# A change to a kernel

A Trainium2 kernel in raw Bass. Each change is traced through the code before it is run; then its result is given, and at the end why.

## The inputs

From the reference program:

~~~python
kernel_name = 'mk_adaln_ffn_d2_seqx_r8_6ee376'
~~~

The reference program's inputs, by name, type and shape:

~~~text
x: float32 [32, 128, 128]
fside_BxS_0: float32 [32, 128]
cond_1024: float32 [32, 128]
L0_cond_coeffs: float32 [3, 3, 3]
L0_ffn_Wg: float32 [128, 8]
L0_ffn_bg: float32 [8]
L0_ffn_W1: float32 [8, 128, 256]
L0_ffn_b1: float32 [8, 256]
L0_ffn_W2: float32 [8, 256, 128]
L0_ffn_b2: float32 [8, 128]
L1_cond_Wx: float32 [128, 128]
L1_cond_Wh: float32 [128, 128]
L1_cond_b: float32 [128]
L1_ffn_ln_scale: float32 [128]
L1_ffn_ln_bias: float32 [128]
L1_ffn_gate_w: float32 [8, 128]
L1_ffn_Wg: float32 [8, 128, 256]
L1_ffn_Wu: float32 [8, 128, 256]
L1_ffn_Wd: float32 [8, 256, 128]
L1_ffn_sWg: float32 [128, 256]
L1_ffn_sWu: float32 [128, 256]
L1_ffn_sWd: float32 [256, 128]
~~~

## The kernel

This version passes the check below. Parts that the changes do not touch are left out, as marked.

~~~python
from contextlib import ExitStack
import concourse.bass as bass
from concourse import mybir
ALU = mybir.AluOpType
ACT = mybir.ActivationFunctionType
F32 = mybir.dt.float32
F32R = mybir.dt.float32r
I32 = mybir.dt.int32
U32 = mybir.dt.uint32
AX_X = mybir.AxisListType.X
P = 128
B, T, D = 32, 128, 128
E, HID, TOPK = 8, 256, 2
NC = HID // P
STEPS = 16
BLK = STEPS * B
TOK = T * B
NB = TOK // BLK
NT = BLK // P
# ... lines 20 to 29 left out
ALL_SLOTS, FULL_SLOTS = TOPK * TOK // P + E - 1, (32, 40)
assert all(full <= TOPK * blocks * BLK // P - (E - 1) for full, blocks in zip(FULL_SLOTS, (GROUPS[CUT][-1] + 1, SPLIT)))
SLOTS = tuple(n for full in FULL_SLOTS for n in (full, ALL_SLOTS - full))
SEGMENTS = E, 2 * E, E, 2 * E
DONE = tuple(TOPK * blocks * BLK // P + E - 1 for blocks in (GROUPS[CUT][-1] + 1, SPLIT))
FIRST_SLOT = tuple(part * FULL_SLOTS[layer] for layer in range(2) for part in range(2))
SHARED_SLOTS = NT
# ... lines 37 to 41 left out
ROW = D + 2
PAD_ROWS = E * REGION
PAD_DEST = 1.0e6
ROWS_RING, OUT_RING, OUT_MARKS = 18, 24, 12
AHEAD, ACT_LAG, DOWN_LAG = (4, 3), 2, (4, 3)
STATE_RING, SILU_RING, ACT_RING, WEIGHT_RING, WEIGHTS_AHEAD = (6, 4), 3, (8, 4), 3, 2
DEPTH = 3
CONSTS = {}
for _name, _size in (("ident", P), ("tri", P), ("ones", P), ("center", P), ("ramp", E), ("region", E), ("ids", TOK // P * TOPK),
                     ("dest", max(LAYER_SLOTS)), ("full", TOK // P), ("whole", TOK // P), ("upto", 4 * E * E), ("slot", max(WIDE)), ("power", NT), ("pad", ROW)):
    CONSTS[_name] = slice(sum(s.stop - s.start for s in CONSTS.values()),
                          sum(s.stop - s.start for s in CONSTS.values()) + _size)
CONST_COLS = CONSTS["pad"].stop
ROWS_AT, COPY_ROWS_AT, RANKS_AT, LAST_RANKS_AT = 0, (1, 2), 1, 15
PAIR_AT, SILU_AT, DOWN_AT = (((2, 3), (5, 6)), ((8, 9), (11, 12))), (4, 10), ((13, 14), (15, 15))
LOGIT1_AT, ROUTER_TANH_AT = (4, 7), 12
TURN_X1_AT, COPY_X1_AT, XP_AT = 10, 11, (13, 14)
FILL = [{s: 2 for s in range(STEPS) if s not in (TURN_X1_AT, *XP_AT)}, {1: 2}, {1: 2}] + (NB - 4) * [{}] + [{1: 2, 10: 2}]
GAP_FILL = 20
VAR_STEP = 4
ONE_AT = {0: (1,), 1: (4,)}, {0: (2, 3), 2: (5,), 3: (6,), 4: (7,)}
def scatter_step(m):
# ... lines 64 to 70 stand in the diff
    return n if n < 2 else n - n % 2
def rows_at(q):
    first = q + AHEAD[1] - SHARED_SLOTS
    rows = range(first if q >= SHARED_SLOTS else 0, first + 1) if q >= SHARED_SLOTS - 1 else ()
    return [r for r in rows if r < LAYER_SLOTS[1]]
FIRST_X1_AT, FIRST_TURN_AT = 66, ALL_SLOTS + 2
HELD_ROWS = ALL_SLOTS // ROWS_RING * ROWS_RING + -(-BLK // ROW)
SUM_FROM = 60
HALF_SUMS = -(-(ALL_SLOTS - SUM_FROM) // 4) * 4
FIRST_OUT = 2
def sums_until(n):
    return n + 1 + min(n + 1, HALF_SUMS // 4)
LAST_STD_BEHIND = 3
def b_use(n):
    return 2 * n
def step_col(s):
    return (s % 4) * P + (s // 4) * B
def ring_uses(place, size, count):
    return (count - place + size - 1) // size
def earlier(layer, place, size):
    return ring_uses(place, size, LAYER_SLOTS[0]) if layer else 0
def group_of(n):
    return next((g, blocks.index(n)) for g, blocks in enumerate(GROUPS) if n in blocks)
# ... lines 94 to 97 left out
class Chain:
    def __init__(self, eng, sem):
        self.eng, self.sem, self.n = eng, sem, 0
    def __call__(self, ins):
        self.n += 1
        ins.then_inc(self.sem, 1)
        self.eng.wait_ge(self.sem, self.n)
def constant_tables():
# ... lines 106 to 114 left out
    c[:, CONSTS["ids"]] = t // NT * BLK + p * NT + t % NT + k * TOK
# ... lines 116 to 123 left out
def build(nc, consts, x, fside_BxS_0, cond_1024, L0_cond_coeffs, L0_ffn_Wg, L0_ffn_bg, L0_ffn_W1, L0_ffn_b1,
# ... lines 125 to 127 left out
    results = [nc.dram_tensor(f"results{k}", (TOPK * TOK + LAYER_SLOTS[k] * P, D), F32, kind="Internal").ap() for k in range(2)]
    with ExitStack() as ctx:
        def sb(name, shape, dt=F32):
            return ctx.enter_context(nc.sbuf_tensor(name, shape, dt))
        def sem(name):
            return ctx.enter_context(nc.semaphore(name))
        def by_layer(name):
            return [sem(f"{name}{k}") for k in range(2)]
        def by_part(name):
            return [sem(f"{name}{k}") for k in range(4)]
# ... lines 138 to 149 left out
        banks = ctx.enter_context(nc.psum_tensor("banks", [P, 8, BLK], F32))
# ... lines 151 to 164 left out
        count_ps = banks[:, 0, 0:E], bank_c[:, 2 * P:2 * P + E], turned_ps[:, RANKS_ROW % 2, 2 * P:2 * P + E]
        def rank_ps(layer, n):
            return bank_b if layer == 0 else turned_ps[:, RANKS_ROW % 2, :] if n == NB - 1 else bank_c
        first_w = sb("first_w", [P, 3 * NT * TOPK * ROW + 7 * BLK])
# ... lines 169 to 182 left out
        hT, base = sb("hT", [P, (NB + 1) * BLK]), sb("base", [P, NB, BLK])
        parts_buf = sb("parts", [P, NB * TOPK * BLK])
        parts = parts_buf.rearrange("p (n k t) -> p n k t", n=NB, k=TOPK)
        sfac_buf, xT, hrow0 = carve(parts_buf, (3, BLK), (2, BLK), (2, GT, TOPK, ROW))
        sfac = sfac_buf[0:96, :, :]
        stream = sb("stream", [P, 3 * BLK])
        x1T, zt, z = (stream[:, k * BLK:(k + 1) * BLK] for k in range(3))
        hrow1, silu_out, gated, work = carve(first_w, (3, NT, TOPK, ROW), (2, BLK), (2, BLK), (1, 3 * BLK))
# ... lines 191 to 206 left out
        before = [sb(f"before{q}", [P, NT, E]) for q in range(2)]
# ... lines 208 to 211 left out
        rows = [next(carve(buf, (ROWS_RING, ROW))) for buf in (hT[:, BLK:], wgu)]
# ... lines 213 to 219 left out
        (consts_in, params_in, cond_in, w1_in, w2_in, bias_in, wgu_in, wd_in, shared_in, small_in, rnn_w_in,
         parts0_in, y_out) = [
            sem(s) for s in ("consts_in", "params_in", "cond_in", "w1_in", "w2_in", "bias_in", "wgu_in", "wd_in", "shared_in",
                             "small_in", "rnn_w_in", "parts0_in", "y_out")]
        x_in = [sem(f"x_in{n}") for n in range(NB)]
        (cleared, sfac_ready, params_turned, pcol_copied, pcol_ready, gate1_ready, gate1_taken) = [
            sem(s) for s in ("cleared", "sfac_ready", "params_turned", "pcol_copied", "pcol_ready", "gate1_ready", "gate1_taken")]
        (x_turned, x_copied, poly_ready, poly_taken, z_ready, z_turned, z_copied, logits_ready) = [
            sem(s) for s in ("x_turned", "x_copied", "poly_ready", "poly_taken", "z_ready", "z_turned", "z_copied", "logits_ready")]
        rank_ready, rank_taken = by_layer("rank_ready"), by_layer("rank_taken")
        d_ready, th_ready, chosen_ready, gates_ready, pos_ready = [
            by_layer(s) for s in ("d_ready", "th_ready", "chosen_ready", "gates_ready", "pos_ready")]
        ends_ready, table_ready, pads_done = [by_part(s) for s in ("ends_ready", "table_ready", "pads_done")]
        sums_ready, most_counted, most_taken, counted = [sem(s) for s in ("sums_ready", "most_counted", "most_taken", "counted")]
        count_taken = sem("count_taken")
        scattered = [[[sem(f"scattered{k}{q}{pick}") for pick in range(TOPK)] for q in range(2 + k)] for k in range(2)]
        (x1_ready, x1_turned, x1_copied, rnn_ready, h_done, b_ready, b_free, var_ready, rstd_ready) = [
            sem(s) for s in ("x1_ready", "x1_turned", "x1_copied", "rnn_ready", "h_done", "b_ready", "b_free", "var_ready", "rstd_ready")]
        (pair_ready, silu_done, prod_done, down1_done, base_done, wgu_cast, wgu_split, high_ready, slot_silu) = [
            sem(s) for s in ("pair_ready", "silu_done", "prod_done", "down1_done", "base_done", "wgu_cast", "wgu_split", "high_ready", "slot_silu")]
        weight_ready, act_turned, act_copied = sem("weight_ready"), sem("act_turned"), sem("act_copied")
        turned, state_ready, up_ready, slot_act, result_ready, y_ready = [
            by_layer(s) for s in ("turned", "state_ready", "up_ready", "slot_act", "result_ready", "y_ready")]
        one_added, summed, half_added = sem("one_added"), sem("summed"), sem("half_added")
        rows_in = [sem(f"rows_in{s}") for s in range(ROWS_RING)]
        results_out = [sem(f"results_out{s}") for s in range(OUT_MARKS)]
        parts1_in = [sem(f"parts1_in{n}") for n in range(NB)]
        dve_chain, scatter_go = sem("dve_chain"), sem("scatter_go")
        def next_blocks(g):
            return GROUPS[g + 1] if g + 1 < NG else ()
        def hcols(n, off=0, size=BLK):
            return bass.ds((n + 1) * BLK + off, size)
        def counted_after(layer, n):
            return layer and {SPLIT - 1: 1, NB - 1: 2}.get(n)
        def table_values(eng, d, at, count, most):
            return nc.values_load_multi_w_load_instructions(
                tables[d][0:1, bass.ds(at, count)], engines=[eng.engine], min_val=0, max_val=most,
                skip_runtime_bounds_check_because="the vector engine clamped the table's values")[1]
        def shared(w, part, c):
            return w[:, part * HID + c * P:part * HID + (c + 1) * P]
        x_quarters = x.rearrange("b (n q r) d -> q b n (r d)", n=NB, q=4)
        y_quarters = out.rearrange("b (n q r) d -> q b n (r d)", n=NB, q=4)
        result_rows = [r[0:TOPK * TOK, :].rearrange("(k n p r) d -> n p k (r d)", k=TOPK, n=NB, r=NT) for r in results]
        block = ctx.enter_context(nc.Block())
        @block.sync
        def _(sp):
            def load_x(first, blocks):
                for q in range(4):
                    sp.dma_start(base[q * B:(q + 1) * B, first:first + blocks, :], x_quarters[q][:, first:first + blocks, :]).then_inc(
                        x_in[first], 16)
            def finish_regions(d):
                sp.wait_ge(ends_ready[d], 1)
                for row in table_values(sp, d, PADS_AT_COL[d], E, PAD_ROWS - P):
                    sp.dma_start(regions[d // 2][bass.ds(row, P), :], const["pad"]).then_inc(pads_done[d], 16)
            def slot_rows(d, middle=lambda: None):
                layer, start = d // 2, FIRST_SLOT[d]
                sp.wait_ge(table_ready[d], 1)
                for j in range(SLOTS[d]):
                    if j % READ == 0:
                        first_rows = table_values(sp, d, ROWS_AT_COL[d] + j, READ, PAD_ROWS)
                    if j == 0:
                        sent_until = (CUT + 1, NG, SPLIT, NB)[d]
                        for q, sent in enumerate(scattered[layer]):
                            for pick in range(TOPK):
                                sp.wait_ge(sent[pick], 16 * tiles_on(layer, q, sent_until))
                        if d % 2:
                            sp.wait_ge(pads_done[d], 16 * (E + 1))
                    r = start + j
                    if r >= ROWS_RING:
                        sp.wait_ge(y_ready[layer], layer * SHARED_SLOTS + r - ROWS_RING + 1)
                    s = r % ROWS_RING
                    sp.dma_start(rows[layer][:, s, :], regions[layer][bass.ds(first_rows[j % READ], P), :]).then_inc(rows_in[s], 16)
                    if j == PADS_AT[layer]:
                        middle()
            def results_landed(layer, count):
# ... lines 295 to 301 stand in the diff
                    sp.dma_start(w2.rearrange("p (e c d) -> p e c d", c=NC, d=D)[:, :, c, :],
                                  L0_ffn_W2[:, c * P:(c + 1) * P, :].rearrange("e h d -> h e d")).then_inc(w2_in, 16)
                sp.dma_start(b2, L0_ffn_b2.rearrange("e d -> (e d)").partition_broadcast(P)).then_inc(bias_in, 16)
                sp.dma_start(sw_raw[:, 0:HID], L1_ffn_sWg).then_inc(shared_in, 16)
                sp.dma_start(sw_raw[:, HID:2 * HID], L1_ffn_sWu).then_inc(shared_in, 16)
                sp.dma_start(sw_raw[:, 2 * HID:].rearrange("p (c d) -> p c d", c=NC), L1_ffn_sWd.rearrange("(c h) d -> h c d", c=NC)).then_inc(shared_in, 16)
                wgu_v = wgu.rearrange("p (e g h) -> p e g h", e=E, g=2)
                sp.dma_start(wgu_v[:, :, 0, :], L1_ffn_Wg.rearrange("e d h -> d e h")).then_inc(wgu_in, 16)
                sp.dma_start(wgu_v[:, :, 1, :], L1_ffn_Wu.rearrange("e d h -> d e h")).then_inc(wgu_in, 16)
                for c in range(NC):
                    sp.dma_start(wd.rearrange("p (e c d) -> p e c d", c=NC, d=D)[:, :, c, :],
                                  L1_ffn_Wd[:, c * P:(c + 1) * P, :].rearrange("e h d -> h e d")).then_inc(wd_in, 16)
                sp.dma_start(wx[:, :], L1_cond_Wx).then_inc(rnn_w_in, 16)
                sp.dma_start(wh[:, :], L1_cond_Wh).then_inc(rnn_w_in, 16)
            sp.dma_start(const_sb[:, :], consts).then_inc(consts_in, 16)
            sp.dma_start(xpow[B:, :], fside_BxS_0.unsqueeze(0).to_broadcast([2, B, D])).then_inc(cond_in, 16)
            load_x(0, 1)
            sp.wait_ge(cleared, 1)
            sp.dma_start(prow[ROW_H0:ROW_H0 + B, :], cond_1024).then_inc(params_in, 16)
            sp.dma_start(prow[ROW_GATE:ROW_GATE + E, :], L1_ffn_gate_w).then_inc(params_in, 16)
            for row, v in ((ROW_LNS, L1_ffn_ln_scale), (ROW_LNB, L1_ffn_ln_bias), (ROW_CB, L1_cond_b)):
                sp.dma_start(prow[row:row + 1, :], v.rearrange("(o d) -> o d", o=1)).then_inc(params_in, 16)
# ... lines 324 to 335 left out
            for n in range(NB):
# ... lines 337 to 342 left out
                sp.dma_start(parts[:, n, :, :], result_rows[0][n]).then_inc(parts0_in, 16)
# ... lines 344 to 349 left out
            for n in range(FIRST_OUT):
                sp.wait_ge(summed, sums_until(n))
                for q in range(4):
                    sp.dma_start(y_quarters[q][:, n, :], base[q * B:(q + 1) * B, n, :]).then_inc(y_out, 16)
# ... lines 354 to 356 left out
            for n in range(FIRST_OUT, NB):
                sp.wait_ge(summed, sums_until(n))
                for q in (2, 3):
                    sp.dma_start(y_quarters[q][:, n, :], base[q * B:(q + 1) * B, n, :]).then_inc(y_out, 16)
            sp.wait_ge(y_out, NB * 4 * 16)
        @block.gpsimd
        def _(pool):
# ... lines 364 to 399 left out
            def send_result(layer, r):
# ... lines 401 to 403 left out
                pool.wait_ge(y_ready[layer], layer * SHARED_SLOTS + r + 1)
# ... lines 405 to 420 left out
            for r in range(LAYER_SLOTS[1]):
                for i, at in enumerate(SCATTER_AT):
# ... lines 423 to 428 left out
        def _(act):
# ... lines 430 to 438 left out
            def copy_z(n):
# ... lines 440 to 446 left out
                for k in range(TOPK):
                    ins = nc.scalar.copy(hrow0[:, g % 2, part * NT:(part + 1) * NT, k, 0:D], src)
                ins.then_inc(z_copied, 1)
            def router_tanh(layer, n):
                act.wait_ge(d_ready[layer], n + 1)
                part = slice(0, tiles_of(layer, n))
                nc.scalar.activation(rt["th"][:, part, :], rt["d"][:, part, :], ACT.Tanh,
                                     scale=0.5 / (TEMP if layer == 0 else 1.0)).then_inc(th_ready[layer], 1)
            def cast_wgu(e):
                cols_e = slice(e * 2 * HID, (e + 1) * 2 * HID)
# ... lines 457 to 462 left out
            def gelu(j, e):
# ... lines 464 to 466 left out
                for c in range(NC):
                    chunk = slice(c * P, (c + 1) * P)
                    ins = nc.scalar.activation(act_col[0][:, j % ACT_RING[0], chunk], up_of(j)[:, chunk], ACT.Gelu,
                                               bias=pcol[:, bass.ds(e * NC + ROW_B1 + c, 1)])
                ins.then_inc(slot_act[0], 1)
            def copy_act(q):
                act.wait_ge(act_turned, q - SHARED_SLOTS + 1)
# ... lines 474 to 476 left out
            def slots0():
                count = LAYER_SLOTS[0]
                for j in range(AHEAD[0]):
                    copy_turned0(j)
                for j in range(count):
# ... lines 482 to 486 left out
                    if j + AHEAD[0] < count:
                        copy_turned0(j + AHEAD[0])
# ... lines 489 to 497 left out
            def copy_rows(n, p, k):
# ... lines 499 to 503 left out
                ins = nc.scalar.copy(hrow1[:, n % 3, :, k, 0:D], bank_b.rearrange("p (t d) -> p t d", t=NT))
                if k == TOPK - 1:
                    ins.then_inc(b_free, 1)
# ... lines 507 to 512 left out
            def stream_body(i, p):
                post, ahead = i > 0, i + 1 < NB
                for s in range(STEPS):
# ... lines 516 to 523 left out
                    if ahead and s == COPY_X1_AT:
# ... lines 525 to 528 left out
            def round_turned(r):
# ... lines 530 to 532 left out
                if r >= STATE_RING[1]:
                    act.wait_ge(up_ready[1], SHARED_SLOTS + r - STATE_RING[1] + 1)
# ... lines 535 to 540 left out
            def slots1():
                last, lag, count = NB - 1, ACT_LAG, SHARED_SLOTS + LAYER_SLOTS[1]
                for k in range(TOPK):
                    copy_rows(last, last % 2, k)
                for q in range(count):
# ... lines 546 to 548 left out
                    if q >= SHARED_SLOTS + lag:
                        copy_act(q - lag)
                    for r in rows_at(q):
                        round_turned(r)
                    if q == POST_AT["two"]:
# ... lines 554 to 588 left out
            for n in range(FIRST_OUT, NB):
                act.wait_ge(summed, sums_until(n))
                for q in (0, 1):
                    act.dma_start(y_quarters[q][:, n, :], base[q * B:(q + 1) * B, n, :]).then_inc(y_out, 16)
        @block.vector
        def _(dve):
# ... lines 595 to 612 left out
            def condition(n):
# ... lines 614 to 620 left out
                dve.tensor_tensor(zt, p1, zt, ALU.add).then_inc(poly_taken, 1)
# ... lines 622 to 626 left out
                dve.tensor_tensor(z, p0, zt, ALU.add).then_inc(z_ready, 1)
# ... lines 628 to 633 left out
            def logits0(g):
                dve.wait_ge(logits_ready, GROUPS[g][-1] + 1)
                tiles = tiles_of(0, g)
                link(dve.tensor_tensor(rt["logit"][:, 0:tiles, :], logit_ps[:, 0:tiles * E].rearrange("p (t e) -> p t e", e=E),
                                       per_expert(gate_b0, tiles), ALU.add))
            def variance1(n, p):
                dve.wait_ge(b_free, b_use(n) + 1)
                for t in range(NT):
                    ins = dve.bn_stats(stats[:, t, :], hrow1[:, n % 3, t, 0, 0:D])
                link(ins)
                for t in range(NT):
                    ins = dve.bn_aggr(moments[:, t, :], stats[:, t, :])
                link(ins)
                dve.tensor_scalar(var[:, :], moments[:, :, 1:2].squeeze(2), LN_EPS, None, ALU.add).then_inc(var_ready, 1)
            def logits1(n):
# ... lines 649 to 659 left out
                link(dve.tensor_tensor(logit, logit, per_expert(gate_b1, NT), ALU.add))
            def choose_one(layer, n):
# ... lines 662 to 669 left out
                link(dve.scalar_tensor_tensor(out=d2, in0=one1, scalar=NEG, in1=d, op0=ALU.mult, op1=ALU.add))
                dve.tensor_reduce(m2, d2, AX_X, ALU.max).then_inc(d_ready[layer], 1)
                dve.wait_ge(d_ready[layer], n + 1)
            def choose_two(layer, n):
# ... lines 674 to 680 left out
                if layer == 0:
                    dve.tensor_tensor(mask[:, 0:tiles, :], one1, two, ALU.add).then_inc(chosen_ready[0], 1)
                else:
                    link(dve.tensor_tensor(mask[:, 0:tiles, :], one1, two, ALU.add))
                    now, after = before[n % 2], before[1 - n % 2]
                    for t in range(NT - 1):
                        link(dve.tensor_tensor(now[:, t + 1, :], now[:, t, :], mask[:, t, :], ALU.add))
                    dve.tensor_tensor(after[:, 0, :], now[:, NT - 1, :], mask[:, NT - 1, :], ALU.add).then_inc(chosen_ready[1], 1)
# ... lines 689 to 692 left out
            def gate_values(layer, n):
                tiles = tiles_of(layer, n)
                th, num, den, e = (rt[k][:, 0:tiles, :] for k in ("th", "num", "den", "e"))
                e2 = rt["e"][:, 0:tiles, E:E + 1].squeeze(2)
                dve.wait_ge(th_ready[layer], n + 1)
                link(dve.tensor_scalar(den, th, -1.0, 1.0, ALU.mult, ALU.add))
                dve.reciprocal(den, den)
                link(dve.tensor_scalar(num, th, 1.0, None, ALU.add))
                link(dve.tensor_tensor(e, num, den, ALU.mult))
                dve.tensor_scalar(rs["top"][:, 0:tiles], e2, 1.0, None, ALU.add)
                link(dve.tensor_reduce(rs["sum"][:, 0:tiles], rt["e"][:, 0:tiles, 0:E], AX_X, ALU.add))
                link(dve.scalar_tensor_tensor(out=rs["den"][:, 0:tiles], in0=rs["sum"][:, 0:tiles], scalar=(EPS0, EPS1)[layer],
                                              in1=rs["top"][:, 0:tiles], op0=ALU.mult, op1=ALU.add))
                link(dve.reciprocal(rs["inv"][:, 0:tiles], rs["den"][:, 0:tiles]))
            def gate_rows(layer, n, q):
                tiles = tiles_of(layer, n)
                e2, hrow = rt["e"][:, 0:tiles, E:E + 1].squeeze(2), hrows[layer][:, q, :, :, :]
                ring = 2 + layer
                if n >= ring:
                    for pick in range(TOPK):
                        dve.wait_ge(scattered[layer][q][pick], 16 * tiles_on(layer, q, n))
                dve.tensor_copy(hrow[:, 0:tiles, 0, D:D + 1].squeeze(2), rs["inv"][:, 0:tiles])
                if layer:
                    dve.tensor_copy(hrow[:, 0:tiles, :, D + 1:D + 2].squeeze(3), ids[:, n, :, :])
                dve.tensor_tensor(hrow[:, 0:tiles, 1, D:D + 1].squeeze(2), e2, rs["inv"][:, 0:tiles], ALU.mult).then_inc(gates_ready[layer], 1)
                dve.wait_ge(gates_ready[layer], n + 1)
            def gates(layer, n, q):
                gate_values(layer, n)
                gate_rows(layer, n, q)
            def positions(layer, n, q):
# ... lines 723 to 727 left out
                dve.tensor_tensor(rank, rank_ps(layer, n)[:, 0:tiles * E].rearrange("p (t e) -> p t e", e=E),
                                  per_expert(const["region"], tiles), ALU.add).then_inc(rank_taken[layer], 1)
# ... lines 730 to 733 left out
                if layer == 0:
                    link(dve.tensor_reduce(new_choices[:, :], rt["mask"][:, 0:tiles, :].rearrange("p t e -> p e t"), AX_X, ALU.add))
                dve.wait_ge(rank_taken[layer], n + 1)
                for k, chosen in enumerate(("one1", "two")):
                    ins = dve.tensor_tensor(picks[k][:, 0:tiles, :], rank, rt[chosen][:, 0:tiles, :], ALU.mult)
                link(ins)
                if layer == 0 and n < NG - 1:
                    ins = dve.tensor_tensor(choices[:, :], choices[:, :], new_choices[:, :], ALU.add)
                    if n == CUT:
                        ins.then_inc(sums_ready, 1)
                for k in range(TOPK):
                    ins = dve.tensor_reduce(pos_f[:, 0:tiles, k:k + 1].squeeze(2), picks[k][:, 0:tiles, :], AX_X, ALU.add)
                link(ins)
                dve.tensor_copy(poss[layer][q][:, 0:tiles, :], pos_f[:, 0:tiles, :]).then_inc(pos_ready[layer], 1)
            def find_ends(d):
# ... lines 749 to 751 left out
                link(dve.tensor_tensor(ends[:, 0:E], all_counts, const["region"], ALU.add))
                dve.tensor_copy(tables[d][:, PADS_AT_COL[d]:], ends[:, 0:E]).then_inc(ends_ready[d], 1)
                dve.wait_ge(ends_ready[d], 1)
            def sum_up_to(d, tiles):
# ... lines 756 to 759 left out
                link(dve.tensor_reduce(ends[:, 0:n], upto_v[:, :, :], AX_X, ALU.add))
            def count_tiles(d, some_counts, threshold):
# ... lines 762 to 765 left out
                link(dve.tensor_reduce(blocks[:, 0:n], filled[:, :, :], AX_X, ALU.add))
            def find_blocks(d):
                n = SEGMENTS[d]
                if d % 2 == 0:
                    count_tiles(d, early_counts, "whole")
                    sum_up_to(d, blocks[:, 0:E])
                    link(dve.tensor_scalar(over[:, :], ends[:, 0:E], -float(FULL_SLOTS[d // 2]), 0.0, ALU.add, ALU.max))
# ... lines 773 to 783 left out
            def sum_table(d):
# ... lines 785 to 790 left out
                link(dve.tensor_reduce(slot_e, passed[:, :, :], AX_X, ALU.add))
                link(dve.tensor_tensor(passed[:, :, :], passed[:, :, :], blocks[:, 0:SEGMENTS[d]].unsqueeze(1).to_broadcast(by_slot), ALU.mult))
                link(dve.tensor_reduce(starts, passed[:, :, :], AX_X, ALU.add))
            def write_table(d):
# ... lines 795 to 798 left out
                if d % 2:
                    link(dve.tensor_scalar(starts, starts, used[:, 0:1], None, ALU.add))
# ... lines 801 to 804 left out
                link(dve.scalar_tensor_tensor(out=slot_row, in0=starts, scalar=float(P), in1=slot_row, op0=ALU.mult, op1=ALU.add))
# ... lines 806 to 816 left out
            def gate_result(layer, r, e=None):
                s, q = r % OUT_RING, layer * SHARED_SLOTS + r
# ... lines 819 to 822 left out
                row, y = rows[layer][:, r % ROWS_RING, :], y_row[:, s, :]
                gate, result = row[:, D:D + 1], result_of(layer, q)
                if layer == 0:
                    link(dve.tensor_tensor(y, result, b2[:, bass.ds(e * D, D)], ALU.add))
                    result = y
                dve.tensor_tensor(y_dest[:, s:s + 1], row[:, D + 1:D + 2], const["dest"][:, r:r + 1], ALU.min)
                dve.tensor_scalar(y, result, gate, None, ALU.mult).then_inc(y_ready[layer], 1)
            def slots0():
                lag, count, experts = DOWN_LAG[0], LAYER_SLOTS[0], {}
                for j in range(-WEIGHTS_AHEAD, count + lag):
                    w = j + WEIGHTS_AHEAD
                    if w < count:
                        if w % READ == 0:
                            d = int(w >= SLOTS[0])
                            experts.update(enumerate(table_values(dve, d, w - FIRST_SLOT[d], READ, E - 1), w))
# ... lines 838 to 845 left out
            def add_one(n):
                dve.wait_ge(x_in[load_of(n)], 4 * 16)
                dve.wait_ge(parts0_in, 16 * (n + 1))
                dve.tensor_tensor(parts[:, n, 0, :], base[:, n, :], parts[:, n, 0, :], ALU.add).then_inc(one_added, 1)
            def sum_x1(n):
                dve.wait_ge(one_added, n + 1)
                dve.tensor_tensor(base[:, n, :], parts[:, n, 0, :], parts[:, n, 1, :], ALU.add).then_inc(x1_ready, 1)
# ... lines 853 to 859 left out
            def add_shared(n, p):
                dve.wait_ge(down1_done, NC * (n + 1))
                dve.wait_ge(x1_ready, n + 1)
                block_rows = base[:, bass.ds(n, 1), :].squeeze(1)
                dve.tensor_tensor(block_rows, acc[:, p, :], block_rows, ALU.add).then_inc(base_done, 1)
            def stream_body(i, p):
                post, ahead = i > 0, i + 1 < NB
                if 2 <= i <= SPLIT:
                    positions(1, i - 2, (i - 2) % 3)
                if i == SPLIT + 1:
                    find_blocks(2)
                if post:
                    variance1(i - 1, 1 - p)
                if i >= 2:
                    add_shared(i - 2, p)
                for n in ONE_AT[0].get(i, ()):
                    add_one(n)
                if ahead:
                    sum_x1(i + 1)
                if i == 0:
                    split_wgu()
                if post:
                    multiply(i - 1, 0)
                    logits1(i - 1)
                    choose(1, i - 1)
# ... lines 885 to 891 stand in the diff
                    positions(1, i - 1, (i - 1) % 3)
            def split_wgu():
                for e in range(E):
                    dve.wait_ge(wgu_cast, e + 1)
                    cols_e = slice(e * 2 * HID, (e + 1) * 2 * HID)
                    dve.tensor_tensor(wgu_lo[:, cols_e], wgu[:, cols_e], wgu_hi[:, cols_e].bitcast(F32), ALU.subtract).then_inc(wgu_split, 1)
            def split_turned(r):
                dve.wait_ge(high_ready, r + 1)
                if r >= STATE_RING[1]:
                    dve.wait_ge(up_ready[1], SHARED_SLOTS + r - STATE_RING[1] + 1)
                dve.tensor_tensor(state_lo[:, r % STATE_RING[1], :], turned_of(1, r), state_hi[:, r % STATE_RING[1], :].bitcast(F32),
                                  ALU.subtract).then_inc(state_ready[1], 1)
            def multiply_slot(q):
                dve.wait_ge(slot_silu, q + 1)
                r = q - SHARED_SLOTS
                if r >= ACT_RING[1]:
                    dve.wait_ge(act_turned, r - ACT_RING[1] + 1)
                into = act_col[1] if r < 0 else act_row
                dve.tensor_tensor(into[:, q % ACT_RING[1], :], silu_row[:, q % SILU_RING, :], up_ps[:, q % 2, HID:2 * HID],
                                  ALU.mult).then_inc(slot_act[1], 1)
            def add_shared_slot(q):
                dve.wait_ge(result_ready[1], q + 1)
                tile = base[:, NB - 1, q * P:(q + 1) * P]
                dve.tensor_tensor(tile, result_of(1, q), tile, ALU.add).then_inc(y_ready[1], 1)
            def finish(q):
                if q < SHARED_SLOTS:
                    add_shared_slot(q)
                else:
                    gate_result(1, q - SHARED_SLOTS)
                    if q - SHARED_SLOTS >= SUM_FROM:
                        add_half(q - SHARED_SLOTS - SUM_FROM)
            def slots1():
                lag, last = DOWN_LAG[1], NB - 1
                for q in range(SHARED_SLOTS + LAYER_SLOTS[1]):
# ... lines 926 to 932 stand in the diff
                        variance1(last, last % 2)
                    for r in rows_at(q):
                        split_turned(r)
                    if q >= lag:
                        finish(q - lag)
                    if q == POST_AT["logits"]:
                        logits1(last)
                    if q == POST_AT["one"]:
                        choose_one(1, last)
                    if q == POST_AT["two"]:
                        choose_two(1, last)
                    if q == POST_AT["gates"]:
                        gate_values(1, last)
                    if q == POST_AT["rows"]:
                        gate_rows(1, last, last % 3)
                    if q == POST_AT["blocks"]:
                        find_blocks(3)
                    if q == POST_AT["slots"]:
                        make_table(3)
                for q in range(SHARED_SLOTS + LAYER_SLOTS[1] - lag, SHARED_SLOTS + LAYER_SLOTS[1]):
                    finish(q)
            def add_half(piece):
                n, k, half = piece // 4, piece // 2 % TOPK, slice(piece % 2 * BLK // 2, (piece % 2 + 1) * BLK // 2)
                if piece % 4 == 0:
                    dve.wait_ge(parts1_in[n], 16)
# ... lines 958 to 963 stand in the diff
                dve.tensor_tensor(base[:, n, :], base[:, n, :], parts[:, n, 1, :], ALU.add).then_inc(summed, 1)
            dve.memset(xpow[0:32, :], 1.0)
            dve.memset(choices[:, :], 0.0)
            dve.memset(before[0][:, 0, :], 0.0)
            dve.memset(used[:, :], 0.0)
            dve.wait_ge(consts_in, 16)
            for g in range(3):
                dve.tensor_copy(delta[32 * g:32 * g + 32, :], const_sb[32 * g:32 * g + 32, 32 * g:32 * g + 32])
            dve.wait_ge(cond_in, 3 * 16)
            dve.tensor_tensor(ypow[:, 1, :], ypow[:, 0, :], ypow[:, 0, :], ALU.mult)
            link(dve.tensor_tensor(xpow[64:96, :], xpow[64:96, :], xpow[64:96, :], ALU.mult))
            for c in (2, 1, 0):
                link(dve.tensor_scalar(scond[:, c, :], ypow[:, 0, :], coef[:, 3 + c:4 + c], coef[:, c:c + 1], ALU.mult, ALU.add))
                link(dve.scalar_tensor_tensor(out=scond[:, c, :], in0=ypow[:, 1, :], scalar=coef[:, 6 + c:7 + c],
                                              in1=scond[:, c, :], op0=ALU.mult, op1=ALU.add))
                factor(0, c)
            condition(0)
            dve.wait_ge(small_in, 2 * 16)
            for g in range(NG):
                nexts = next_blocks(g)
                for n in nexts[:1]:
# ... lines 985 to 991 left out
                gates(0, g, g % 2)
# ... lines 993 to 996 left out
                    dve.wait_ge(most_counted, 1)
                    dve.tensor_copy(early_counts, most_ps).then_inc(most_taken, 1)
                for n in nexts[1:]:
                    if n >= POOL_FACTORS:
                        factors(n)
                for n in nexts:
                    if n >= EARLY:
                        condition(n)
            dve.wait_ge(most_taken, 1)
            find_blocks(0)
            make_table(0)
            find_ends(1)
            dve.wait_ge(gate1_ready, 1)
            dve.tensor_copy(gate_b1[:, :], gate1_ps[:, 0:E])
            dve.tensor_copy(wgate1c[:, :], gate1_ps[:, E:2 * E]).then_inc(gate1_taken, 1)
            find_blocks(1)
            sum_table(1)
            dve.wait_ge(bias_in, 16)
            slots0()
            for i in range(NB):
                stream_body(i, i % 2)
# ... lines 1018 to 1025 stand in the diff
                return nc.tensor.matmul(dst, w, v, start=start, stop=stop, **kw)
            def turn(bank, tiles, ready):
                for t, tile in enumerate(tiles):
                    ins = nc.tensor.transpose(bank[:, t * P:(t + 1) * P], tile, ident)
                ins.then_inc(ready, 1)
            def turn_x(n):
                pe.wait_ge(x_in[load_of(n)], 4 * 16)
                if n:
                    pe.wait_ge(x_copied, n)
                turn(turn_x_ps, [base[:, n, t * P:(t + 1) * P] for t in range(NT)], x_turned)
            def polynomial(n):
                for c in (2, 1, 0):
                    pe.wait_ge(sfac_ready, 3 * n + 3 - c)
                    k = 3 * n + 2 - c
                    if k >= len(poly_ps):
                        last, power = divmod(k - len(poly_ps), 3)
                        pe.wait_ge(*((z_ready, last + 1) if power == 2 else (poly_taken, 2 * last + power + 1)))
                    mm(poly_ps[k % len(poly_ps)], xpow[:, :], sfac[:, c, :]).then_inc(poly_ready, 1)
            def rows_and_logits(n):
                pe.wait_ge(z_ready, n + 1)
                if n:
                    pe.wait_ge(z_copied, n)
# ... lines 1048 to 1052 left out
                for t in range(NT):
                    at = (part * NT + t) * E
                    ins = mm(logit_ps[:, at:at + E], z[:, t * P:(t + 1) * P], wgate0[:, :])
                ins.then_inc(logits_ready, 1)
            def ranks0(g):
# ... lines 1058 to 1066 left out
                for t in range(1, tiles):
                    ins = mm(dst[:, t * E:], const["ones"], mask[:, 0:(tiles - t) * E], start=False, stop=(t == tiles - 1), skip_group_check=True)
                ins.then_inc(rank_ready[0], 1)
# ... lines 1070 to 1089 left out
            def turn_rows(layer, r):
                s = r % ROWS_RING
                pe.wait_ge(rows_in[s], 16 * (earlier(layer, s, ROWS_RING) + r // ROWS_RING + 1))
                if r >= 2:
                    pe.wait_ge(state_ready[layer], r - 1)
                elif layer:
                    pe.wait_ge(rank_taken[1], NB - 1)
                if layer and r == RANKS_ROW:
                    pe.wait_ge(rank_taken[1], NB)
                    pe.wait_ge(count_taken, 2)
                nc.tensor.transpose(turned_of(layer, r), rows[layer][:, s, 0:D], ident).then_inc(turned[layer], 1)
            def hidden_slot(j):
# ... lines 1102 to 1105 left out
                for c in range(NC):
                    chunk = slice(c * P, (c + 1) * P)
                    ins = mm(up_of(j)[:, chunk], slot_w1[:, j % WEIGHT_RING, chunk], state0[:, j % STATE_RING[0], :])
                ins.then_inc(up_ready[0], 1)
            def gate_and_up(q, e):
                pe.wait_ge(slot_act[1], q - 1)
                r = q - SHARED_SLOTS
# ... lines 1113 to 1118 left out
            def shared_gate_and_up(q):
# ... lines 1120 to 1123 left out
                for c in range(2 * NC):
                    chunk = slice(c * P, (c + 1) * P)
                    ins = mm(up_ps[:, q % 2, chunk], sw_raw[:, chunk], hT[:, hcols(NB - 1, q * P, P)])
                ins.then_inc(up_ready[1], 1)
            def turn_act(q):
                r = q - SHARED_SLOTS
# ... lines 1130 to 1135 left out
            def slot_down(layer, j, w, at):
                if layer and j >= SHARED_SLOTS:
                    pe.wait_ge(act_copied, j - SHARED_SLOTS + 1)
# ... lines 1139 to 1145 left out
                for c in range(NC):
                    ins = mm(result_of(layer, j), act_col[layer][:, j % ACT_RING[layer], c * P:(c + 1) * P],
                             w[:, bass.ds(at + c * P, P)], start=(c == 0), stop=(c == NC - 1))
                ins.then_inc(result_ready[layer], 1)
            def slots0():
                lag, count = DOWN_LAG[0], LAYER_SLOTS[0]
                experts = {}
                for j in range(AHEAD[0]):
                    turn_rows(0, j)
                for j in range(count + lag):
                    if j + AHEAD[0] < count:
                        turn_rows(0, j + AHEAD[0])
                    if j == FIRST_TURN_AT:
                        pe.wait_ge(state_ready[0], count)
                        turn_back(0)
                    if j < count:
                        if j % READ == 0:
                            d = int(j >= SLOTS[0])
                            if j == FIRST_SLOT[d]:
                                pe.wait_ge(table_ready[d], 1)
                            for k, e in enumerate(table_values(pe, d, j - FIRST_SLOT[d], READ, E - 1)[:count - j]):
                                experts[j + k] = e
                        hidden_slot(j)
                    if j >= lag:
                        slot_down(0, j - lag, w2, experts.pop(j - lag) * HID)
            def slots1():
                act_lag, lag, last, count = ACT_LAG, DOWN_LAG[1], NB - 1, SHARED_SLOTS + LAYER_SLOTS[1]
                experts = {}
# ... lines 1174 to 1185 stand in the diff
                        d, j = (2, r) if r < SLOTS[2] else (3, r - SLOTS[2])
                        if j == 0:
                            pe.wait_ge(table_ready[d], 1)
                        if j % READ == 0:
                            for k, e in enumerate(table_values(pe, d, j, READ, E - 1)[:SLOTS[d] - j]):
                                experts[r + k] = e
                        gate_and_up(q, experts[r])
                    if q == 1:
                        logits1(last, range(NT))
                    if SHARED_SLOTS <= q - act_lag < count:
                        turn_act(q - act_lag)
                    if lag <= q < SHARED_SLOTS + lag:
                        slot_down(1, q - lag, sw_raw, 2 * HID)
                    if r < 0:
                        for row in rows_at(q):
                            turn_rows(1, row)
                    if q >= SHARED_SLOTS + lag:
                        slot_down(1, q - lag, wd, experts.pop(q - lag - SHARED_SLOTS) * HID)
            def turn_back(n):
                pe.wait_ge(x1_ready, n + 1)
                if n:
                    pe.wait_ge(x1_copied, n)
                if n >= 3:
                    pe.wait_ge(rank_taken[1], n - 2)
                turn(bank_c, [base[:, n, t * P:(t + 1) * P] for t in range(NT)], x1_turned)
            def rnn_input(n, p, k):
# ... lines 1212 to 1215 left out
                cols = slice(k * BLK // 2, (k + 1) * BLK // 2)
# ... lines 1217 to 1227 left out
            def logits1(n, tiles):
                if tiles[0] == 0:
                    pe.wait_ge(b_free, b_use(n) + 1)
                for t in tiles:
                    ins = mm(bank_b[:, t * E:(t + 1) * E], hT[:, hcols(n, t * P, P)], wgate1c[:, :])
                if tiles[-1] == NT - 1:
                    ins.then_inc(b_ready, 1)
            def pair(n, c, part, k):
# ... lines 1236 to 1238 left out
                off = k * BLK // 2
                ins = mm(pair_ps[:, part, off:off + BLK // 2], shared(sw_raw, part, c), hT[:, hcols(n, off, BLK // 2)])
                if k:
                    ins.then_inc(pair_ready, 1)
            def down1(n, p, c, tiles):
# ... lines 1244 to 1247 left out
                for t in tiles:
                    tile = slice(t * P, (t + 1) * P)
                    ins = mm(acc[:, p, tile], gated[:, c, tile], shared(sw_raw, 2, c), start=(c == 0 and t == 0),
                             stop=(c == NC - 1), skip_group_check=True)
                if tiles[-1] == NT - 1:
                    ins.then_inc(down1_done, 1)
# ... lines 1254 to 1257 left out
            def stream_body(i, p):
                post, ahead = i > 0, i + 1 < NB
                for s in range(STEPS):
                    rnn_step(i, p, s)
                    for _ in range(FILL[i].get(s, 0)):
                        if ahead:
# ... lines 1264 to 1282 left out
                    if ahead:
# ... lines 1284 to 1368 left out
~~~

## The check

Each version is built for the chip and then run in the instruction-level simulator with its race detector on. The run must end, and the outputs must be finite and agree with the reference within bounds. A version can fail by a data race, a semaphore race, a deadlock, NaN or inf, wrong values, a read of memory that it has not written, or a refusal by the build. The simulator fills memory that was never written with NaN and refuses most reads of bytes that still belong to an earlier tile.

## Change 1, to the kernel above

~~~diff
--- before.py
+++ after.py
@@ -64,7 +64,7 @@
     last = m - (SPLIT - 1) * NT * TOPK
     return 2 * STEPS + 3 + 2 * m if last < 0 else STEPS * (NB - 1) + 1 + 3 * last // 2
 POST_AT = {"logits": 3, "one": 4, "two": 5, "gates": 8, "rows": 9, "ranks": 11, "blocks": 14, "slots": 16}
-RANKS_ROW = POST_AT["ranks"] + AHEAD[1] - SHARED_SLOTS
+RANKS_ROW = POST_AT["ranks"] + 1 + AHEAD[1] - SHARED_SLOTS
 SCATTER_AT, PADS_AT = [0] * NT * TOPK + list(range(NT * TOPK, 2 * NT * TOPK)), (20, 32)
 LOADED_TOGETHER = range(2, NB, 2)
 def load_of(n):
@@ -295,7 +295,11 @@
                 for s in range(OUT_MARKS):
                     sp.wait_ge(results_out[s], 16 * (earlier(layer, s, OUT_MARKS) + ring_uses(s, OUT_MARKS, count)))
             def load_parts(n):
-                sp.dma_start(parts[:, n, :, :], result_rows[1][n]).then_inc(parts1_in[n], 16)
+                if n < NB - 1:
+                    sp.dma_start(parts[:, n, :, :], result_rows[1][n]).then_inc(parts1_in[n], 16)
+                else:
+                    for half in (slice(0, BLK // 2), slice(BLK // 2, BLK)):
+                        sp.dma_start(parts[:, n, :, half], result_rows[1][n][:, :, half]).then_inc(parts1_in[n], 16)
             def load_weights():
                 sp.dma_start(w1.rearrange("p (e h) -> p e h", e=E), L0_ffn_W1.rearrange("e d h -> d e h")).then_inc(w1_in, 16)
                 for c in range(NC):
@@ -885,7 +889,13 @@
                     multiply(i - 1, 1)
                     if i == NB - 1:
                         make_table(2)
-                    gates(1, i - 1, (i - 1) % 3)
+                    if ahead:
+                        gates(1, i - 1, (i - 1) % 3)
+                    else:
+                        gate_values(1, i - 1)
+                        multiply_slot(0)
+                        multiply_slot(1)
+                        gate_rows(1, i - 1, (i - 1) % 3)
                 for n in ONE_AT[1].get(i, ()):
                     add_one(n)
                 if i >= SPLIT:
@@ -926,7 +936,8 @@
                     if q == POST_AT["ranks"]:
                         positions(1, last, last % 3)
                         find_ends(3)
-                    multiply_slot(q)
+                    if q >= 2:
+                        multiply_slot(q)
                     if q == 1:
                         add_shared(last - 1, (last - 1) % 2)
                     if q == 2:
@@ -958,6 +969,14 @@
                 if k:
                     dve.wait_ge(half_added, 2 * n + piece % 2 + 1)
                 dve.tensor_tensor(base[:, n, half], base[:, n, half], parts[:, n, k, half], ALU.add).then_inc((half_added, summed)[k], 1)
+            def add_last(n):
+                for k, half in enumerate((slice(0, BLK // 2), slice(BLK // 2, BLK))):
+                    dve.wait_ge(parts1_in[n], 16 * (k + 1))
+                    link(dve.tensor_tensor(base[:, n, half], base[:, n, half], parts[:, n, 0, half], ALU.add))
+                    ins = dve.tensor_tensor(base[:, n, half], base[:, n, half], parts[:, n, 1, half], ALU.add)
+                    if k == 0:
+                        link(ins)
+                ins.then_inc(summed, 1)
             def add_parts(n):
                 dve.wait_ge(parts1_in[n], 16)
                 link(dve.tensor_tensor(base[:, n, :], base[:, n, :], parts[:, n, 0, :], ALU.add))
@@ -1018,8 +1037,9 @@
             slots1()
             for piece in range(LAYER_SLOTS[1] - SUM_FROM, HALF_SUMS):
                 add_half(piece)
-            for n in range(HALF_SUMS // 4, NB):
+            for n in range(HALF_SUMS // 4, NB - 1):
                 add_parts(n)
+            add_last(NB - 1)
         @block.tensor
         def _(pe):
             def mm(dst, w, v, start=True, stop=True, **kw):
@@ -1174,12 +1194,12 @@
                 state_rows(last)
                 for q in range(count + lag):
                     r = q - SHARED_SLOTS
+                    if r >= 0:
+                        for row in rows_at(q):
+                            turn_rows(1, row)
                     if q == POST_AT["ranks"]:
                         pe.wait_ge(state_ready[1], RANKS_ROW - 1)
                         ranks1(last)
-                    if r >= 0:
-                        for row in rows_at(q):
-                            turn_rows(1, row)
                     if r < 0:
                         shared_gate_and_up(q)
                     elif q < count:
~~~

### Trace

1. Hunks in order.
- `RANKS_ROW` goes from 11+3-4 = 10 to 11. It indexes `turned_ps[:, RANKS_ROW % 2, ...]` in `count_ps` and `rank_ps`, and sets the waits in `turn_rows`.
- `load_parts(n)` for n = 7 becomes two DMAs, columns 0:256 and 256:512 of `parts[:, 7]`, both on `parts1_in[7]`, +16 each.
- In the DVE `stream_body`, at i = 7, `multiply_slot(0)` and `multiply_slot(1)` stand between `gate_values` and `gate_rows`. They touch `slot_silu`, `slot_act[1]`, `act_col[1]`, `up_ps` and `silu_row`.
- DVE `slots1` calls `multiply_slot(q)` only for q >= 2.
- A new `add_last(n)` touches `base[:, 7]`, `parts[:, 7]`, `parts1_in[7]`, `dve_chain` and `summed`.
- The tail runs `add_parts` up to NB-2, then `add_last(NB - 1)`.
- PE `slots1` does `turn_rows` before the ranks at q = 11.

2. Bank parity of the ranks. NB = 4096/512 = 8 and SHARED_SLOTS = 4. `rows_at(3)` gives 0, 1, 2; `rows_at(4)` gives 3; `rows_at(11)` gives 10; `rows_at(12)` gives 11. PE at q = 11 now turns row 10, then waits `state_ready[1]` >= 10 and runs `ranks1(last)`, whose result `rank_ps` reads from `turned_ps[:, 1]`. Is row 9, the last odd row, still being read? `split_turned` increments `state_ready[1]` once per row after waiting `high_ready`, so a count of 10 covers rows 0 to 9 for both ACT and DVE, assuming `turned_of(1, r)` alternates with r % 2 as the wait `state_ready >= r - 1` implies. Row 10 lies in the other half. The bank is free.

3. Can that order block? Row 10 needs `state_ready` >= 9, which is row 8, split at DVE q = 9. The ranks need row 9, split at DVE q = 10, which itself needs `up_ready[1]` >= 4+9-4+1 = 10, PE's slot q = 9. DVE reaches `positions(1, last)` at q = 11 before splitting row 10, and PE has already turned row 10 without needing that split. Row 11 at PE q = 12 waits `rank_taken[1]` >= 8 and `count_taken` >= 2, given by `positions` and presumably the counting at DVE q = 11. Row 10 also needs `rows_in[10]`; SP issues it with no `y_ready` wait because 10 < 18. No cycle shows.

4. `multiply_slot(0)` and `(1)` moved earlier. For q = 0 and 1, r is -4 and -3, so there is no `act_turned` wait and `into` is `act_col[1]`, slots 0 and 1. Each waits `slot_silu` >= 1 and 2. Do ACT and PE reach these slots without `gate_rows(1, 6)` or `positions(1, 6)`, which DVE now issues later? PE finishes its stream body, runs `state_rows(last)`, then `shared_gate_and_up(0)`. DVE has done `logits1(6)`, `choose(1, 6)` and `multiply(6, 1)` already, and ACT's tanh for block 6 is met in `gate_values`. The first printed PE wait that needs `positions(1, 6)` is `elif layer: pe.wait_ge(rank_taken[1], NB - 1)` in `turn_rows` at q = 3, behind the first two up slots. PE's `logits1(last, ...)` at q = 1 comes after the slot 1 matmuls. Lines 1120 to 1123 and ACT's lines 546 to 548 are left out and are not guessed at. The printed code gives no cycle.

5. Does the early write overlap a PE read, should `act_col[1]` share bytes with `gated`? `down1(6)` is at steps 13 to 15, before `shared_gate_and_up(0)` on PE. The Trainium skill's TensorE page states that matmuls complete in program order, so `up_ready`, then `slot_silu`, puts the DVE write after those reads. `gate_values` ends in a `link`, so `gate_rows` still reads a finished `rs["inv"]`. `slot_act[1]` counts still rise in q order: 1, 2 in the stream body, then q = 2 onward, with no double call because of `if q >= 2`.

6. `summed` counts. ALL_SLOTS = 64+7 = 71, so HALF_SUMS = ceil(11/4)*4 = 12, which is three blocks at two increments each, 6. `add_parts` for n = 3..6 gives 4, and `add_last` gives 1, total 11. `sums_until(7)` = 8 + min(8, 3) = 11. The final wait matches. The k = 0 sum is linked before the k = 1 work, and the last instruction carries the increment, so both halves of `base[:, 7]` are done before the output DMA.

7. Shapes of the half loads. `result_rows[1][7]` is [128, 2, 512]; its half is [128, 2, 256], and so is `parts[:, 7, :, half]`. The last dim is contiguous, 1 KiB runs. The total is 32 increments on `parts1_in[7]`.

8. Who meets the first wait of `add_last`? For k = 0 it is `dve.wait_ge(parts1_in[n], 16 * (k + 1))`, that is >= 16, then DVE reads `parts[:, 7, 0, 0:256]`. SP issues both half DMAs in the loop with nothing between: `for half in (...): sp.dma_start(...).then_inc(parts1_in[n], 16)`. Both can be in flight together. The skill's DMA page says the 16 increments come one per SDMA engine as each finishes, that completion is not FIFO per issuing engine, and that two DMAs in flight on one semaphore let a wait for the first pass on the second's increments. With 128 partitions, k = 16. For example, 15 engines finishing half 0 plus one that has also finished half 1 account for 31 at most, while a mix such as 10 from half 0 and 6 from half 1 already reaches 16. So the value 16 does not say half 0 landed.

9. Does something else close it? DVE reaches `add_last` late, after `add_parts(6)`, but `add_parts(6)` waits on `parts1_in[6]`, a different semaphore, and says nothing about block 7. No SP wait lies between the two halves. The wait for k = 1, >= 32, is sound but comes after the first two additions.

10. Compare with similar places. `rows_in` has one semaphore per ring slot, `results_out` has 12 marks, `parts1_in` had one DMA per semaphore, and `load_x` puts four DMAs on one semaphore but is waited for at 4*16. `parts0_in` is waited for at 16*(n+1) on one semaphore; whether SP waits between those loads stands in lines left out, so it settles nothing here.

11. Weighing. The bank switch, the reordering, the earlier multiplies and the counts hold as printed. The partial wait at 16 with 32 increments outstanding is a wait that different increments can meet, and it exists on every schedule as an ordering fault. The unordered read of `parts[:, 7, :, 0:256]` is its consequence. Values may well come out right in one run. The forecast is a semaphore race on `parts1_in[7]`.

Verdict before the run: it fails with a semaphore race (chance of passing: 10 in 100).

### Result

The version failed with a semaphore race.

~~~text
SemaphoreRace: DVE (I-9310) waits for semaphore $250 parts1_in7 >= 16, which can be met by SP (I-1462) (incremented it to 16) and also by SP (I-1463) (incremented it to 32): on hardware the wait may pass after either.
~~~

## Trying a fix

Step 8 found this fault. The message's DVE wait `parts1_in7 >= 16` is the k = 0 wait of `add_last`; SP's I-1462 and I-1463 are the two half loads, taking $250 to 16 and 32. Each half needs its own count, and `parts0_in`, finished at 128, can carry the second.

~~~diff
--- before.py
+++ after.py
@@ -299,6 +299,6 @@
                     sp.dma_start(parts[:, n, :, :], result_rows[1][n]).then_inc(parts1_in[n], 16)
                 else:
-                    for half in (slice(0, BLK // 2), slice(BLK // 2, BLK)):
-                        sp.dma_start(parts[:, n, :, half], result_rows[1][n][:, :, half]).then_inc(parts1_in[n], 16)
+                    for half, landed in ((slice(0, BLK // 2), parts1_in[n]), (slice(BLK // 2, BLK), parts0_in)):
+                        sp.dma_start(parts[:, n, :, half], result_rows[1][n][:, :, half]).then_inc(landed, 16)
             def load_weights():
                 sp.dma_start(w1.rearrange("p (e h) -> p e h", e=E), L0_ffn_W1.rearrange("e d h -> d e h")).then_inc(w1_in, 16)
@@ -972,5 +972,5 @@
             def add_last(n):
                 for k, half in enumerate((slice(0, BLK // 2), slice(BLK // 2, BLK))):
-                    dve.wait_ge(parts1_in[n], 16 * (k + 1))
+                    dve.wait_ge(*((parts0_in, 16 * (NB + 1)) if k else (parts1_in[n], 16)))
                     link(dve.tensor_tensor(base[:, n, half], base[:, n, half], parts[:, n, 0, half], ALU.add))
                     ins = dve.tensor_tensor(base[:, n, half], base[:, n, half], parts[:, n, 1, half], ALU.add)
~~~

Each half now has its own semaphore: `parts1_in[7]` ends at 16 and `parts0_in` goes from 128 to 144. The reused one adds no semaphore. Its ninth increment should follow DVE's wait for 128 in `add_one(7)`, since the layer 1 results that the load reads come from later DVE work; the SP lines between are left out. A fault hidden behind the first one, in the moved ranks or multiplies, is the remaining risk. Chance of passing: 87 in 100.

The patched version passed the check.

The run confirms that a separate semaphore for each half, each waited for at its full count, removes the reported race; the patched version was not run on a chip. The patch cures the fault and gives up neither half load nor an overlap. It reuses `parts0_in`, whose ninth increment is safe if it is ordered after DVE's wait for 128, or after the eight increments that this wait counts; the forecast rests that partly on left-out SP lines. The moved ranks and early multiplies passed along with it, none tested alone.

## Why change 1 failed

The Trainium skill's DMA page decides the case: a DMA's 16 increments come from engines that finish independently, so two DMAs in flight on one semaphore can fill a count that was meant for one of them. Before the change, `parts1_in[7]` had one DMA and a wait at its full 16. A chip can be harmed: DVE could add stale bytes of `parts[:, 7, :, 0:256]` (not run).

The trace in hindsight. The forecast was right. Steps 8 and 9 decided it, with the cause the message reports. Step 8 has a muddled example: "15 engines finishing half 0 plus one that has also finished half 1 account for 31 at most". The engines it names post 16 increments, or 17 if the one is the sixteenth engine, not 31. Its next example, 10 and 6, is right. Steps 2 and 4 rested partly on left-out lines: the parity of `turned_of`, and ACT's slot code. The patched version keeps the bank switch, the reordered turns and the early `multiply_slot` calls and passes, which settles those doubts for the simulator only. The data race of step 11 is a likely consequence but was not reported.

To carry over. When several DMAs are in flight together on one semaphore, as when one load is split, check every wait below their total: such a count does not show that a given piece has landed; the full total, or a semaphore for each piece, does.
